# Semaphore thresholds of the expert, store and long-convolution loops rebased: an opening count of one for seven semaphores, and a first group of v_done counts from the projection

A Trainium2 kernel in raw Bass, reviewed for correctness before it was run.

## The reference

~~~python
import numpy as np
import jax
import jax.numpy as jnp
def _softmax(x, axis=-1):
    return jax.nn.softmax(x, axis=axis)
def _gelu(x):
    return jax.nn.gelu(x, approximate=True)
def _silu(x):
    return jax.nn.silu(x)
def _sigmoid(x):
    return jax.nn.sigmoid(x)
def _layernorm(x, axis=-1, eps=1e-05):
    m = jnp.mean(x, axis=axis, keepdims=True)
    v = jnp.var(x, axis=axis, keepdims=True)
    return (x - m) / jnp.sqrt(v + eps)
def _scatter_add(tgt, idx, src, axis=0):
    return tgt.at[idx].add(src)
def _segment_sum(src, seg, n):
    return jax.ops.segment_sum(src, seg, n)
kernel_name = 'mk_adaln_d1_jaxref_r8_b32f40'
def setup_inputs(seed: int=0):
    np.random.seed(seed)
    _w = jnp.asarray
    def _L0_attn_setup():
        import jax, jax.numpy as jnp
        import numpy as np
        EMB_DIM = 33
        FREQ = 10.0
        ORDER = 2
        def _hyena_filter(L, D, w1, b1, w2, b2, filt_bias, filt_decay):
            t = jnp.linspace(0.0, 1.0, L)[:, None]
            bands = jnp.linspace(0.0, EMB_DIM - 1.0, EMB_DIM)[None, :]
            pe = jnp.sin(t * bands * FREQ)
            h = jnp.sin(FREQ * (pe @ w1.T + b1)) @ w2.T + b2
            h = h.reshape(L, ORDER, D).transpose(1, 2, 0)
            t_window = jnp.linspace(0.0, 1.0, L)[None, None, :]
            decay = jnp.exp(-jnp.exp(filt_decay)[..., None] * t_window)
            h = h * decay + filt_bias[..., None]
            return h * (1.0 / L)
        def _depthwise_conv3(x, w, b):
            xp = jnp.pad(x, ((0, 0), (0, 0), (1, 1)))
            return w[:, 0, None] * xp[:, :, :-2] + w[:, 1, None] * xp[:, :, 1:-1] + w[:, 2, None] * xp[:, :, 2:] + b[:, None]
        key = jax.random.key(seed)
        ks = jax.random.split(key, 8)
        B, L, D = (2, 512, 128)
        OD = (ORDER + 1) * D
        std = 0.02
        return {'u': jax.random.normal(ks[0], (B, L, D), jnp.float32), 'w_in': jax.random.normal(ks[1], (OD, D), jnp.float32) * std, 'b_in': jnp.zeros((OD,), jnp.float32), 'conv_w': jax.random.normal(ks[2], (OD, 3), jnp.float32) * std, 'conv_b': jnp.zeros((OD,), jnp.float32), 'w1': jax.random.normal(ks[3], (64, EMB_DIM), jnp.float32) * std, 'b1': jnp.zeros((64,), jnp.float32), 'w2': jax.random.normal(ks[4], (ORDER * D, 64), jnp.float32) * std, 'b2': jnp.zeros((ORDER * D,), jnp.float32), 'filt_bias': jnp.zeros((ORDER, D), jnp.float32), 'filt_decay': jnp.ones((ORDER, D), jnp.float32) * -3.0, 'w_out': jax.random.normal(ks[5], (D, D), jnp.float32) * std, 'b_out': jnp.zeros((D,), jnp.float32)}
    _L0_attn_in = _L0_attn_setup()
    def _L0_ffn_setup():
        import jax, jax.numpy as jnp
        import numpy as np
        H = 128
        I = 64
        E = 32
        TOP_K = 6
        N_GROUP = 8
        TOPK_GROUP = 4
        SCALE = 2.5
        N_SHARED = 2
        SI = I * N_SHARED
        B, S = (2, 128)
        key = jax.random.key(seed)
        ks = jax.random.split(key, 8)
        x = jax.random.normal(ks[0], (B, S, H), jnp.float32)
        gate_weight = jax.random.normal(ks[1], (E, H), jnp.float32) * 0.02
        e_score_correction_bias = jax.random.normal(ks[2], (E,), jnp.float32) * 0.01
        experts_gate_up = jax.random.normal(ks[3], (E, 2 * I, H), jnp.float32) * 0.02
        experts_down = jax.random.normal(ks[4], (E, H, I), jnp.float32) * 0.02
        shared_gate_w = jax.random.normal(ks[5], (SI, H), jnp.float32) * 0.02
        shared_up_w = jax.random.normal(ks[6], (SI, H), jnp.float32) * 0.02
        shared_down_w = jax.random.normal(ks[7], (H, SI), jnp.float32) * 0.02
        return {'x': x, 'gate_weight': gate_weight, 'e_score_correction_bias': e_score_correction_bias, 'experts_gate_up': experts_gate_up, 'experts_down': experts_down, 'shared_gate_w': shared_gate_w, 'shared_up_w': shared_up_w, 'shared_down_w': shared_down_w}
    _L0_ffn_in = _L0_ffn_setup()
    _L0_c = _w((lambda *s: np.random.randn(*s).astype(np.float32) * 0.05)(4, 128))
    _L0_wmod = _w((lambda *s: np.random.randn(*s).astype(np.float32) * 0.05)(128, 6 * 128) * 128 ** (-0.5))
    _d = {'L0_attn_u': _L0_attn_in['u'], 'L0_attn_w_in': _L0_attn_in['w_in'], 'L0_attn_b_in': _L0_attn_in['b_in'], 'L0_attn_conv_w': _L0_attn_in['conv_w'], 'L0_attn_conv_b': _L0_attn_in['conv_b'], 'L0_attn_w1': _L0_attn_in['w1'], 'L0_attn_b1': _L0_attn_in['b1'], 'L0_attn_w2': _L0_attn_in['w2'], 'L0_attn_b2': _L0_attn_in['b2'], 'L0_attn_filt_bias': _L0_attn_in['filt_bias'], 'L0_attn_filt_decay': _L0_attn_in['filt_decay'], 'L0_attn_w_out': _L0_attn_in['w_out'], 'L0_attn_b_out': _L0_attn_in['b_out'], 'L0_ffn_gate_weight': _L0_ffn_in['gate_weight'], 'L0_ffn_e_score_correction_bias': _L0_ffn_in['e_score_correction_bias'], 'L0_ffn_experts_gate_up': _L0_ffn_in['experts_gate_up'], 'L0_ffn_experts_down': _L0_ffn_in['experts_down'], 'L0_ffn_shared_gate_w': _L0_ffn_in['shared_gate_w'], 'L0_ffn_shared_up_w': _L0_ffn_in['shared_up_w'], 'L0_ffn_shared_down_w': _L0_ffn_in['shared_down_w'], 'L0_c': _L0_c, 'L0_wmod': _L0_wmod}
    _x0 = _d['L0_attn_u']
    _d['L0_attn_u'] = jax.random.normal(jax.random.fold_in(jax.random.key(seed), 1), (4, 512, 128), dtype=_x0.dtype)
    del _x0
    return _d
def reference(L0_attn_u, L0_attn_w_in, L0_attn_b_in, L0_attn_conv_w, L0_attn_conv_b, L0_attn_w1, L0_attn_b1, L0_attn_w2, L0_attn_b2, L0_attn_filt_bias, L0_attn_filt_decay, L0_attn_w_out, L0_attn_b_out, L0_ffn_gate_weight, L0_ffn_e_score_correction_bias, L0_ffn_experts_gate_up, L0_ffn_experts_down, L0_ffn_shared_gate_w, L0_ffn_shared_up_w, L0_ffn_shared_down_w, L0_c, L0_wmod):
    def _L0_attn_ref(u, w_in, b_in, conv_w, conv_b, w1, b1, w2, b2, filt_bias, filt_decay, w_out, b_out):
        import jax, jax.numpy as jnp
        import numpy as np
        EMB_DIM = 33
        FREQ = 10.0
        ORDER = 2
        def _hyena_filter(L, D, w1, b1, w2, b2, filt_bias, filt_decay):
            t = jnp.linspace(0.0, 1.0, L)[:, None]
            bands = jnp.linspace(0.0, EMB_DIM - 1.0, EMB_DIM)[None, :]
            pe = jnp.sin(t * bands * FREQ)
            h = jnp.sin(FREQ * (pe @ w1.T + b1)) @ w2.T + b2
            h = h.reshape(L, ORDER, D).transpose(1, 2, 0)
            t_window = jnp.linspace(0.0, 1.0, L)[None, None, :]
            decay = jnp.exp(-jnp.exp(filt_decay)[..., None] * t_window)
            h = h * decay + filt_bias[..., None]
            return h * (1.0 / L)
        def _depthwise_conv3(x, w, b):
            xp = jnp.pad(x, ((0, 0), (0, 0), (1, 1)))
            return w[:, 0, None] * xp[:, :, :-2] + w[:, 1, None] * xp[:, :, 1:-1] + w[:, 2, None] * xp[:, :, 2:] + b[:, None]
        B, L, D = u.shape
        res = u @ w_in.T + b_in
        res = res.transpose(0, 2, 1)
        res = _depthwise_conv3(res, conv_w, conv_b)
        res = res.reshape(B, ORDER + 1, D, L)
        x = res[:, :-1]
        v = res[:, -1]
        h = _hyena_filter(L, D, w1, b1, w2, b2, filt_bias, filt_decay)
        n_fft = 2 * L
        for n in range(ORDER):
            v_fft = jnp.fft.rfft(v, n=n_fft, axis=-1)
            h_fft = jnp.fft.rfft(h[n], n=n_fft, axis=-1)
            y = jnp.fft.irfft(v_fft * h_fft, n=n_fft, axis=-1)[..., :L]
            v = y * x[:, n]
        return v.transpose(0, 2, 1) @ w_out.T + b_out
    def _L0_ffn_ref(x, gate_weight, e_score_correction_bias, experts_gate_up, experts_down, shared_gate_w, shared_up_w, shared_down_w):
        import jax, jax.numpy as jnp
        import numpy as np
        H = 128
        I = 64
        E = 32
        TOP_K = 6
        N_GROUP = 8
        TOPK_GROUP = 4
        SCALE = 2.5
        N_SHARED = 2
        SI = I * N_SHARED
        B, S = (2, 128)
        b, s, h = x.shape
        xf = x.reshape(-1, h)
        T = xf.shape[0]
        logits = xf.astype(jnp.float32) @ gate_weight.astype(jnp.float32).T
        scores = jax.nn.sigmoid(logits)
        sfc = scores + e_score_correction_bias[None, :]
        gs = E // N_GROUP
        group_scores = sfc.reshape(T, N_GROUP, gs).max(axis=-1)
        _, gidx = jax.lax.top_k(group_scores, TOPK_GROUP)
        gmask = jnp.zeros((T, N_GROUP), bool).at[jnp.arange(T)[:, None], gidx].set(True)
        smask = jnp.repeat(gmask, gs, axis=1)
        masked = jnp.where(smask, sfc, 0.0)
        _, topk_idx = jax.lax.top_k(masked, TOP_K)
        tw = jnp.take_along_axis(scores, topk_idx, axis=1)
        tw = tw / (tw.sum(-1, keepdims=True) + 1e-20)
        tw = (tw * SCALE).astype(xf.dtype)
        combine = jnp.zeros((T, E), xf.dtype).at[jnp.arange(T)[:, None], topk_idx].add(tw)
        def expert_step(acc, inp):
            gu, dn, c = inp
            g = xf @ gu[:I].T
            u = xf @ gu[I:].T
            o = jax.nn.silu(g) * u @ dn.T
            return (acc + c[:, None] * o, None)
        routed, _ = jax.lax.scan(expert_step, jnp.zeros_like(xf), (experts_gate_up, experts_down, combine.T))
        sh = jax.nn.silu(xf @ shared_gate_w.T) * (xf @ shared_up_w.T)
        shared_out = sh @ shared_down_w.T
        return (routed + shared_out).reshape(b, s, h)
    x = L0_attn_u
    mod = (_silu(L0_c) @ L0_wmod).reshape(L0_c.shape[0], 6, 1, -1)
    sa, ca, ga, sb, cb, gb = (mod[:, 0], mod[:, 1], mod[:, 2], mod[:, 3], mod[:, 4], mod[:, 5])
    ga = (2 * (ga >= 0) - 1) * jnp.maximum(jnp.abs(ga), 0.25)
    gb = (2 * (gb >= 0) - 1) * jnp.maximum(jnp.abs(gb), 0.25)
    h = _layernorm(x, axis=-1) * (1 + ca) + sa
    x = x + ga * _L0_attn_ref(h, L0_attn_w_in, L0_attn_b_in, L0_attn_conv_w, L0_attn_conv_b, L0_attn_w1, L0_attn_b1, L0_attn_w2, L0_attn_b2, L0_attn_filt_bias, L0_attn_filt_decay, L0_attn_w_out, L0_attn_b_out)
    h = _layernorm(x, axis=-1) * (1 + cb) + sb
    x = x + gb * _L0_ffn_ref(h, L0_ffn_gate_weight, L0_ffn_e_score_correction_bias, L0_ffn_experts_gate_up, L0_ffn_experts_down, L0_ffn_shared_gate_w, L0_ffn_shared_up_w, L0_ffn_shared_down_w)
    return x
_drawn_inputs = setup_inputs
def setup_inputs(seed=0):
    import zlib
    import numpy as np
    out = dict(_drawn_inputs(seed))
    spreads = {'L0_attn_b_in': (0.0, 0.8),
     'L0_attn_conv_b': (0.0, 0.8),
     'L0_attn_b1': (0.0, 0.8),
     'L0_attn_b2': (0.0, 0.8),
     'L0_attn_filt_bias': (0.0, 0.8),
     'L0_attn_filt_decay': (-3.0, 0.6),
     'L0_attn_b_out': (0.0, 0.34)}
    factors = {'L0_attn_w_in': 8.0,
     'L0_attn_conv_w': 8.0,
     'L0_attn_w1': 8.0,
     'L0_attn_w2': 8.0,
     'L0_attn_w_out': 8.0,
     'L0_ffn_gate_weight': 8.0,
     'L0_ffn_e_score_correction_bias': 8.0,
     'L0_ffn_experts_gate_up': 8.0,
     'L0_ffn_experts_down': 8.0,
     'L0_ffn_shared_gate_w': 8.0,
     'L0_ffn_shared_up_w': 8.0,
     'L0_ffn_shared_down_w': 8.0}
    for name, (base, spread) in spreads.items():
        noise = np.random.default_rng([zlib.crc32(name.encode()), seed]).standard_normal(out[name].shape)
        drawn = base * np.exp(spread * noise) if base else spread * noise
        out[name] = jnp.asarray(drawn.astype(out[name].dtype))
    for name, factor in factors.items():
        out[name] = (out[name] * factor).astype(out[name].dtype)
    return out
~~~

## The kernel before

This version passed the check below.

Parts that the change does not touch are left out, as marked.

~~~python
from contextlib import ExitStack
import concourse.bass as bass
import numpy as np
from concourse import mybir
F32 = mybir.dt.float32
F32R = mybir.dt.float32r
U32 = mybir.dt.uint32
ALU = mybir.AluOpType
ACT = mybir.ActivationFunctionType
AX_X = mybir.AxisListType.X
P = 128
B, L, D = 4, 512, 128
NJ = L // P
NT = B * NJ
ORDER = 2
GROUPS = ORDER + 1
EMB, HID = 33, 64
E, TOP_K, N_GROUP, TOPK_GROUP = 32, 6, 8, 4
GS = E // N_GROUP
ROUTED_SCALE = 2.5
INTER = 64
PAIRS = E // 2
NU = PAIRS + 1
EPS = 1e-5
MAX8 = 8
BIG = 3.0e38
FREQ = 10.0
ROUND = 1.5 * 2.0 ** 23
TWO_PI = (6.28125, 1.9340515136718750e-03, 1.2556659146298881e-06)
PI = 3.1415925
CHUNK = 2
def build(nc, io, out):
    ctx = ExitStack()
    with ctx:
        def sem(name):
            return ctx.enter_context(nc.semaphore(name))
        def sb(name, shape, dt=F32):
            return ctx.enter_context(nc.sbuf_tensor(name, shape, dt))
        def overlay(region, *groups):
            got, most = {}, 0
            for group in groups:
                with ExitStack() as inner:
                    words = 0
                    for name, shape, dt in group:
                        got[name] = inner.enter_context(nc.sbuf_tensor(name, shape, dt))
                        words += int(np.prod(shape[1:]))
                    most = max(most, words)
            sb(region, [P, most + 16])
            return got
        bank = [ctx.enter_context(nc.psum_tensor(f"bank{i}", [P, 512], F32)) for i in range(8)]
# ... lines 51 to 63 left out
        cols = sb("cols", [P, 15])
        conv_bias = sb("conv_bias", [P, GROUPS])
        consts = sb("consts", [P, 16])
        rows = sb("rows", [P, 672])
# ... lines 68 to 77 left out
        big = overlay(
            "region_spectra",
            [("dft_raw", [P, 2, NJ, L], F32), ("h_t", [P, B, L], F32), ("decay", [P, NJ, ORDER * D], F32),
             ("wmod", [P, 6 * D], F32)],
            [("y_hi", [P, 2, NJ, B * D], F32R), ("y_lo", [P, 2, NJ, B * D], F32R)],
# ... lines 83 to 87 left out
        mid = overlay(
            "region_gates",
            [("gates", [P, ORDER, B, L], F32)],
            [("xhat", [P, NT, D], F32), ("comb_t", [2 * E, NT * P], F32R)],
        )
# ... lines 93 to 103 left out
        filt = overlay(
            "region_filter",
            [("pos_t", [EMB + 1, L], F32), ("w1a", [EMB + 1, HID], F32), ("w2a", [HID + 1, ORDER * D], F32),
             ("w_in_t", [P, GROUPS * D], F32), ("wave", [HID + 1, L], F32)],
            [("filt_c", [P, ORDER, NJ, D], F32), ("filt_s", [P, ORDER, NJ, D], F32)],
            [("pick", [2 * E, PAIRS, P], F32R)],
        )
# ... lines 111 to 120 left out
        pos_t, w1a, w2a, w_in_t, wave = (filt[k] for k in ("pos_t", "w1a", "w2a", "w_in_t", "wave"))
        h_hi = tok_hi[:].rearrange("p j b d -> p (j b d)")[:, 0:NJ * ORDER * D].rearrange("p (j c) -> p j c", j=NJ)
        h_lo = tok_lo[:].rearrange("p j b d -> p (j b d)")[:, 0:NJ * ORDER * D].rearrange("p (j c) -> p j c", j=NJ)
        h_time = decay
        x_tiles = x[:].rearrange("p b j d -> p (b j) d")
# ... lines 126 to 128 left out
        SA, CA, GA, SB, CB, GB = range(6)
        DECAY, FBIAS, BOUT, CORR = slice(0, 256), slice(256, 512), slice(512, 640), slice(640, 672)
# ... lines 131 to 138 left out
        var_done, sd_done, xhat_done, xhat_t, h_t_done = (
            sem(n) for n in ("var_done", "sd_done", "xhat_done", "xhat_t", "h_t_done"))
        proj_mm, padded_done, mid_done, gates_done, v_done = (
            sem(n) for n in ("proj_mm", "padded_done", "mid_done", "gates_done", "v_done"))
        z_mm, angle_in, angle_done, wave_done, decay_done, h_mm, h_done, h_hi_done, h_lo_done, hs_mm, hs_used = (
            sem(n) for n in ("z_mm", "angle_in", "angle_done", "wave_done", "decay_done", "h_mm", "h_done",
# ... lines 145 to 150 left out
        attn_mm, x1_done, h2_done, h2_hi_done, h2_lo_done, logits_mm, scores_done, comb_done, comb_tr, comb_t_done = (
            sem(n) for n in ("attn_mm", "x1_done", "h2_done", "h2_hi_done", "h2_lo_done", "logits_mm", "scores_done",
                             "comb_done", "comb_tr", "comb_t_done"))
        gate_mm, up_mm, weight_mm, down_mm, silu_done, gated_done, act_done, act_hi_done, act_lo_done = (
            sem(n) for n in ("gate_mm", "up_mm", "weight_mm", "down_mm", "silu_done", "gated_done", "act_done",
                             "act_hi_done", "act_lo_done"))
        moe_done, moe_tr, out_done, stored = (sem(n) for n in ("moe_done", "moe_tr", "out_done", "stored"))
        dve_chain, act_chain = sem("dve_chain"), sem("act_chain")
        block = ctx.enter_context(nc.Block())
# ... lines 160 to 162 left out
        def _(sp):
            sp.dma_start(c_t[:], io["c_t"]).then_inc(mod_in, 16)
            sp.dma_start(wmod[:], io["wmod"]).then_inc(mod_in, 16)
            sp.dma_start(w1a[:], io["w1a"]).then_inc(filt_in, 16)
            sp.dma_start(pos_t[:], io["pos_t"]).then_inc(filt_in, 16)
            sp.dma_start(w2a[:], io["w2a"]).then_inc(filt_in, 16)
            sp.dma_start(ident[:], io["ident"]).then_inc(proj_in, 16)
            sp.dma_start(w_in_t[:], io["w_in_t"]).then_inc(proj_in, 16)
            sp.dma_start(cols[:], io["cols"]).then_inc(proj_in, 16)
            sp.dma_start(w_out_t[:], io["w_out_t"]).then_inc(proj_in, 16)
            for b in range(B):
                sp.dma_start(x[:, b], io["x"][b].rearrange("(j p) d -> p j d", p=P)).then_inc(x_in[b], 16)
            sp.dma_start(rows[:], io["rows"].rearrange("(a n) -> a n", a=1).to_broadcast([P, 672])).then_inc(const_in, 16)
            sp.dma_start(consts[:], io["consts"]).then_inc(const_in, 16)
            for i in range(2):
                sp.dma_start(dft_raw[:, i], io["dft"][:, i]).then_inc(dft_in[i], 16)
            sp.dma_start(gate_w_t[:], io["gate_w_t"]).then_inc(late_in, 16)
            for q in range(n_chunks):
                a, z = chunk_units(q)
                if q >= 2:
                    sp.wait_ge(w_lo_done, q - 1)
                sp.dma_start(w_stage[:, q % 2, 0:z - a], io["w_experts"][:, a:z]).then_inc(w_in_sem[q % 2], 16)
            sp.wait_ge(inv_mm, ORDER * B)
            sp.dma_start(pick_raw[:], io["pick"]).then_inc(pick_in, 16)
            with sp.Fori(0, B) as b:
                sp.wait_ge(out_done, b + 1)
                sp.dma_start(out[bass.ds(b, 1)].rearrange("o (j p) d -> p (o j) d", p=P), out_tok[:]).then_inc(stored, 16)
            sp.wait_ge(stored, 16 * B)
        @block.gpsimd
        def _(pool):
            for i in range(2):
                pool.wait_ge(dft_hi_done, i + 1)
                nc.gpsimd.tensor_tensor(dft_lo[:, i], dft_raw[:, i], dft_hi[:, i].bitcast(F32),
                                        ALU.subtract).then_inc(dft_lo_done, 1)
            for q in range(n_chunks):
                a, z = chunk_units(q)
                pool.wait_ge(w_hi_done, q + 1)
                nc.gpsimd.tensor_tensor(w_lo[:, a:z], w_stage[:, q % 2, 0:z - a], w_hi[:, a:z].bitcast(F32),
                                        ALU.subtract).then_inc(w_lo_done, 1)
            with pool.Fori(0, ORDER) as n:
                for kt in range(NJ):
                    for part in range(2):
                        pool.wait_ge(y_hi_done, 8 * n + 2 * kt + part + 1)
                        nc.gpsimd.tensor_tensor(y_lo[:, part, kt], y[:, kt % 2, part],
                                                y_hi[:, part, kt].bitcast(F32), ALU.subtract).then_inc(y_lo_done, 1)
            for b in range(B):
                pool.wait_ge(h2_hi_done, b + 1)
                nc.gpsimd.tensor_tensor(h2_lo[:, b], h2[:, b], h2_hi[:, b].bitcast(F32),
                                        ALU.subtract).then_inc(h2_lo_done, 1)
            with pool.Fori(0, B) as b:
                for u in range(NU):
                    pool.wait_ge(act_hi_done, NU * b + u + 1)
                    nc.gpsimd.tensor_tensor(act_lo[:, u % 3], act[:, u % 2], act_hi[:, u % 3].bitcast(F32),
                                            ALU.subtract).then_inc(act_lo_done, 1)
        @block.scalar
        def _(act_e):
            sc = nc.scalar
            act_e.wait_ge(mod_in, 32)
            sc.activation(silu_c[:], c_t[:], ACT.Silu).then_inc(silu_c_done, 1)
            act_e.wait_ge(z_mm, 1)
            sc.activation(angle[:], bank[6][0:HID, :], ACT.Copy, scale=FREQ).then_inc(angle_in, 1)
            act_e.wait_ge(angle_done, 1)
            sc.activation(wave[0:HID], angle[:], ACT.Sin).then_inc(wave_done, 1)
            act_e.wait_ge(const_in, 32)
            sc.activation(rows[:, DECAY], rows[:, DECAY], ACT.Exp).then_inc(act_chain, 1)
            act_e.wait_ge(act_chain, 1)
            for j in range(NJ):
                sc.activation(decay[:, j], rows[:, DECAY], ACT.Exp, scale=consts[:, j:j + 1]).then_inc(decay_done, 1)
            act_e.wait_ge(var_done, 1)
            sc.activation(sd[:], var_eps[:], ACT.Sqrt).then_inc(sd_done, 1)
            for i in range(2):
                act_e.wait_ge(dft_in[i], 16)
                sc.activation(dft_hi[:, i], dft_raw[:, i], ACT.Copy).then_inc(dft_hi_done, 1)
            act_e.wait_ge(mod_done, 1)
            for b in range(B):
                act_e.wait_ge(xhat_t, b + 1)
                sc.activation(h_t[:, b], bank[b % 2][:], ACT.Identity, bias=modT[:, SA, b:b + 1],
                              scale=modT[:, CA, b:b + 1]).then_inc(h_t_done, 1)
            act_e.wait_ge(zero_done, 1)
            for m in range(GROUPS * B):
                g, b = (GROUPS - 1, m) if m < B else ((m - B) // B, m % B)
                dst = v[:, b] if g == GROUPS - 1 else gates[:, g, b]
                act_e.wait_ge(proj_mm, m + 1)
                if m >= 2:
                    act_e.wait_ge(gates_done, m - 1)
                sc.activation(padded[:, m % 2, 1:L + 1], bank[2 + m % 4][:], ACT.Identity,
                              bias=cols[:, g:g + 1]).then_inc(padded_done, 1)
                sc.activation(dst, bank[2 + m % 4][:], ACT.Identity, bias=conv_bias[:, g:g + 1],
                              scale=cols[:, 6 + g:7 + g]).then_inc(mid_done, 1)
            act_e.wait_ge(h_done, 1)
            sc.activation(h_hi, h_time[:], ACT.Copy).then_inc(h_hi_done, 1)
            for q in range(n_chunks):
                a, z = chunk_units(q)
                act_e.wait_ge(w_in_sem[q % 2], 16 * (q // 2 + 1))
                sc.activation(w_hi[:, a:z], w_stage[:, q % 2, 0:z - a], ACT.Copy).then_inc(w_hi_done, 1)
            with act_e.Fori(0, ORDER) as n:
                for b in range(B):
                    act_e.wait_ge(v_t, 4 * n + b + 1)
                    sc.activation(tok_hi[:, :, b], bank[b % 2][:].rearrange("p (j d) -> p j d", j=NJ),
                                  ACT.Copy).then_inc(tok_hi_done, 1)
                for kt in range(NJ):
                    for part in range(2):
                        act_e.wait_ge(y_done, 8 * n + 2 * kt + part + 1)
                        sc.activation(y_hi[:, part, kt], y[:, kt % 2, part], ACT.Copy).then_inc(y_hi_done, 1)
            act_e.wait_ge(pick_in, 16)
            sc.activation(pick[:], pick_raw[:], ACT.Copy).then_inc(pick_done, 1)
            act_e.wait_ge(var_done, 2)
            sc.activation(sd[:], var_eps[:], ACT.Sqrt).then_inc(sd_done, 1)
            for b in range(B):
                act_e.wait_ge(xhat_t, B + b + 1)
                sc.activation(h2[:, b], bank[b % 2][:], ACT.Identity, bias=modT[:, SB, b:b + 1],
                              scale=modT[:, CB, b:b + 1]).then_inc(h2_done, 1)
                act_e.wait_ge(h2_done, b + 1)
                sc.activation(h2_hi[:, b], h2[:, b], ACT.Copy).then_inc(h2_hi_done, 1)
            act_e.wait_ge(logits_mm, 1)
            sc.activation(scores[:].rearrange("p t e -> p (t e)"), bank[2][:], ACT.Sigmoid).then_inc(scores_done, 1)
            for b in range(B):
                act_e.wait_ge(comb_tr, b + 1)
                sc.activation(comb_t[:, b * L:(b + 1) * L], bank[4 + b % 2][0:2 * E, :], ACT.Copy).then_inc(comb_t_done, 1)
            with act_e.Fori(0, B) as b:
                for u in range(NU + 1):
                    if u < NU:
                        act_e.wait_ge(gate_mm, NU * b + u + 1)
                        if u == 0:
                            act_e.wait_ge(act_done, NU * b)
                        if u >= 2:
                            act_e.wait_ge(gated_done, PAIRS * b + u - 1)
                        sc.activation(silu_g[:, u % 2], bank[u % 2][:], ACT.Silu).then_inc(silu_done, 1)
                    if u >= 1:
                        d = u - 1
                        act_e.wait_ge(act_done, NU * b + d + 1)
                        if d == 0:
                            act_e.wait_ge(down_mm, NU * b)
                        if d >= 3:
                            act_e.wait_ge(down_mm, NU * b + d - 2)
                        sc.activation(act_hi[:, d % 3], act[:, d % 2], ACT.Copy).then_inc(act_hi_done, 1)
                act_e.wait_ge(down_mm, NU * b + NU)
                act_e.wait_ge(moe_tr, b)
                sc.activation(moe_t[:], bank[6][:], ACT.Copy, scale=modT[:, GB, bass.ds(b, 1)]).then_inc(moe_done, 1)
        @block.vector
        def _(dve):
            ve = nc.vector
            chain = [0]
            def link(ins):
                chain[0] += 1
                ins.then_inc(dve_chain, 1)
                dve.wait_ge(dve_chain, chain[0])
            def norm_stats(done):
                link(ve.tensor_scalar(var_eps[:], mv[:, :, 1], EPS, None, ALU.add))
                ve.tensor_copy(newton[:], var_eps[:]).then_inc(var_done, 1)
                dve.wait_ge(sd_done, done)
                link(ve.reciprocal(rstd[:], sd[:]))
                link(ve.tensor_tensor(newton[:], rstd[:], rstd[:], ALU.mult))
                link(ve.tensor_tensor(newton[:], newton[:], var_eps[:], ALU.mult))
                link(ve.tensor_scalar(newton[:], newton[:], -0.5, 1.5, ALU.mult, ALU.add))
                link(ve.tensor_tensor(rstd[:], rstd[:], newton[:], ALU.mult))
            def normalise():
# ... lines 320 to 356 left out
            ga_flat = ga[:].rearrange("p b d -> p (b d)")
            sign_flat = ga_sign[:].rearrange("p b d -> p (b d)")
            link(ve.tensor_scalar(sign_flat, bank[7][:], 0.0, 2.0, ALU.is_ge, ALU.mult))
            link(ve.tensor_scalar(sign_flat, sign_flat, -1.0, None, ALU.add))
            link(ve.tensor_tensor(ga_flat, bank[7][:], sign_flat, ALU.mult))
            link(ve.scalar_tensor_tensor(ga_flat, ga_flat, 0.25, sign_flat, ALU.max, ALU.mult))
            dve.wait_ge(const_in, 32)
            ve.tensor_tensor(w_out_g[:], ga[:], w_out_t[:].unsqueeze(1).to_broadcast([P, B, D]), ALU.mult)
            link(ve.tensor_tensor(ga[:], ga[:], rows[:, BOUT].unsqueeze(1).to_broadcast([P, B, D]), ALU.mult))
            for b in range(B):
                last = ve.tensor_tensor(x[:, b], x[:, b], ga[:, b].unsqueeze(1).to_broadcast([P, NJ, D]), ALU.add)
            last.then_inc(ga_done, 1)
            for m in range(GROUPS * B):
                g, b = (GROUPS - 1, m) if m < B else ((m - B) // B, m % B)
                dst = v[:, b] if g == GROUPS - 1 else gates[:, g, b]
                dve.wait_ge(mid_done, m + 1)
                link(ve.scalar_tensor_tensor(dst, padded[:, m % 2, 0:L], cols[:, 3 + g:4 + g], dst, ALU.mult, ALU.add))
                last = ve.scalar_tensor_tensor(dst, padded[:, m % 2, 2:L + 2], cols[:, 9 + g:10 + g], dst,
                                               ALU.mult, ALU.add)
                last.then_inc(gates_done, 1)
            for j in range(NJ):
                dve.wait_ge(h_mm, j // 2 + 1)
                dve.wait_ge(decay_done, j + 1)
                link(ve.tensor_tensor(h_time[:, j], bank[6 + j // 2][:, (j % 2) * 256:(j % 2 + 1) * 256], decay[:, j],
                                      ALU.mult))
                last = ve.tensor_tensor(h_time[:, j], h_time[:, j], rows[:, FBIAS], ALU.add)
            last.then_inc(h_done, 1)
            dve.wait_ge(h_hi_done, 1)
            ve.tensor_tensor(h_lo, h_time[:], h_hi.bitcast(F32), ALU.subtract).then_inc(h_lo_done, 1)
            for kt in range(NJ):
                dve.wait_ge(hs_mm, kt + 1)
                hc, hs = bank[6 + kt % 2][:, 0:256], bank[6 + kt % 2][:, 256:512]
                cos, sin, neg = (consts[:, 4 * i + kt:4 * i + kt + 1] for i in (1, 2, 3))
                dst_c = filt_c[:, :, kt]
                dst_s = filt_s[:, :, kt]
                two = lambda a: a.rearrange("p (n d) -> p n d", n=ORDER)
                ve.tensor_scalar(dst_c, two(hc), cos, None, ALU.mult)
                link(ve.tensor_scalar(dst_s, two(hs), cos, None, ALU.mult))
                ve.scalar_tensor_tensor(dst_c, two(hs), sin, dst_c, ALU.mult, ALU.add)
                ve.scalar_tensor_tensor(dst_s, two(hc), neg, dst_s, ALU.mult, ALU.add).then_inc(hs_used, 1)
            dve.wait_ge(hs_used, NJ)
            with dve.Fori(0, ORDER) as n:
                for b in range(B):
                    dve.wait_ge(tok_hi_done, 4 * n + b + 1)
# ... lines 401 to 421 left out
                for b in range(B):
                    dve.wait_ge(inv_mm, 4 * n + b + 1)
                    ve.tensor_tensor(v[:, b], bank[6 + b % 2][:], gates[:, bass.ds(n, 1), b].rearrange("p o l -> p (o l)"),
                                     ALU.mult).then_inc(v_done, 1)
            for b in range(B):
                dve.wait_ge(attn_mm, b + 1)
# ... lines 428 to 452 left out
            link(ve.tensor_scalar(group_in[:], group_left[:, :, 0:N_GROUP], -BIG, None, ALU.is_equal))
            for s in range(GS):
                last = ve.copy_predicated(masked[:, :, s:E:GS], group_in[:].bitcast(U32), biased[:, :, s:E:GS])
            link(last)
            for t in range(NT):
                last = ve.max(top8[:, t], masked[:, t])
            link(last)
            for t in range(NT):
                last = ve.match_replace(left[:, t], top8[:, t], masked[:, t], -BIG)
            link(last)
            link(ve.tensor_scalar(left[:, :, 0:E], left[:, :, 0:E], -BIG, None, ALU.is_equal))
            link(ve.tensor_tensor(scores[:], scores[:], left[:, :, 0:E], ALU.mult))
            link(ve.tensor_reduce(weight_sum[:], scores[:], AX_X, ALU.add))
            link(ve.tensor_scalar(weight_sum[:], weight_sum[:], 1e-20, None, ALU.add))
            link(ve.reciprocal(weight_sum[:], weight_sum[:]))
            link(ve.tensor_tensor(scores[:], scores[:], weight_sum[:].unsqueeze(2).to_broadcast([P, NT, E]), ALU.mult))
            link(ve.tensor_scalar(scores[:], scores[:], ROUTED_SCALE, None, ALU.mult))
            link(ve.tensor_copy(comb[:, :, 0], scores[:]))
            ve.tensor_tensor(comb[:, :, 1], scores[:], comb[:, :, 0].bitcast(F32), ALU.subtract).then_inc(comb_done, 1)
            with dve.Fori(0, B) as b:
                for u in range(NU + 1):
                    if u < NU:
                        dve.wait_ge(silu_done, NU * b + u + 1)
                        dve.wait_ge(up_mm, NU * b + u + 1)
                    if u < PAIRS:
                        if u == 0:
                            dve.wait_ge(act_done, NU * b)
                        if u >= 2:
                            dve.wait_ge(act_done, NU * b + u - 1)
                        ve.tensor_tensor(gated[:, u % 2], bank[2 + u % 2][:], silu_g[:, u % 2],
                                         ALU.mult).then_inc(gated_done, 1)
                    if 1 <= u <= PAIRS:
                        d = u - 1
                        dve.wait_ge(gated_done, PAIRS * b + d + 1)
                        dve.wait_ge(weight_mm, PAIRS * b + d + 1)
                        if d == 0:
                            dve.wait_ge(act_lo_done, NU * b)
                        if d >= 2:
                            dve.wait_ge(act_lo_done, NU * b + d - 1)
                        ve.tensor_tensor(act[:, d % 2], bank[4 + d % 2][:], gated[:, d % 2],
                                         ALU.mult).then_inc(act_done, 1)
                    if u == PAIRS:
                        dve.wait_ge(act_lo_done, NU * b + u - 1)
                        ve.tensor_tensor(act[:, u % 2], bank[2 + u % 2][:], silu_g[:, u % 2],
                                         ALU.mult).then_inc(act_done, 1)
                dve.wait_ge(moe_tr, b + 1)
                dve.wait_ge(stored, 16 * b)
                ve.tensor_tensor(out_tok[:].rearrange("p j d -> p (j d)"), bank[7][:],
                                 x[:, bass.ds(b, 1)].rearrange("p o j d -> p (o j d)"), ALU.add).then_inc(out_done, 1)
        @block.tensor
        def _(pe):
            te = nc.tensor
            def three(dst, stat, mov, start, stop):
                (sh, sl), (mh, ml) = stat, mov
                te.matmul(dst, sl, mh, start=start, stop=False)
                te.matmul(dst, sh, ml, start=False, stop=False)
                return te.matmul(dst, sh, mh, start=False, stop=stop)
            def halves(hi, lo, *at):
                return hi[at], lo[at]
            pe.wait_ge(mod_in, 32)
            pe.wait_ge(silu_c_done, 1)
            for m in range(6):
                last = te.matmul(bank[6][:, m * B:(m + 1) * B], wmod[:, m * D:(m + 1) * D], silu_c[:], start=True, stop=True)
            last.then_inc(mod_mm, 1)
            pe.wait_ge(rep_done, 1)
            for b in range(B):
                last = te.matmul(bank[7][:, b * D:(b + 1) * D], silu_rep[:, b], wmod[:, GA * D:(GA + 1) * D],
                                 start=True, stop=True)
            last.then_inc(ga_mm, 1)
            pe.wait_ge(filt_in, 48)
            pe.wait_ge(mod_done, 1)
            te.matmul(bank[6][0:HID, :], w1a[:], pos_t[:], start=True, stop=True).then_inc(z_mm, 1)
            pe.wait_ge(proj_in, 64)
            def turn_norm(first):
                for b in range(B):
                    pe.wait_ge(xhat_done, first * B + b + 1)
                    if b >= 2:
                        pe.wait_ge(h2_done if first else h_t_done, b - 1)
                    for j in range(NJ):
                        last = te.transpose(bank[b % 2][:, j * P:(j + 1) * P], xhat[:, b * NJ + j], ident[:])
                    last.then_inc(xhat_t, 1)
            turn_norm(0)
            for m in range(GROUPS * B):
                g, b = (GROUPS - 1, m) if m < B else ((m - B) // B, m % B)
                if m < B:
                    pe.wait_ge(h_t_done, b + 1)
                else:
                    pe.wait_ge(mid_done, m - 3)
                te.matmul(bank[2 + m % 4][:], w_in_t[:, g * D:(g + 1) * D], h_t[:, b], start=True,
                          stop=True).then_inc(proj_mm, 1)
            pe.wait_ge(wave_done, 1)
            pe.wait_ge(zero_done, 1)
            pe.wait_ge(ga_done, 1)
            for j in range(NJ):
                last = te.matmul(bank[6 + j // 2][:, (j % 2) * 256:(j % 2 + 1) * 256], wave[:, j * P:(j + 1) * P], w2a[:],
                                 start=True, stop=True)
                if j % 2:
                    last.then_inc(h_mm, 1)
            pe.wait_ge(h_lo_done, 1)
            pe.wait_ge(dft_lo_done, 2)
            for kt in range(NJ):
                if kt >= 2:
                    pe.wait_ge(hs_used, kt - 1)
                for part in range(2):
                    for j in range(NJ):
                        last = three(bank[6 + kt % 2][:, part * 256:(part + 1) * 256],
                                     halves(dft_hi, dft_lo, slice(None), part, j, slice(kt * P, (kt + 1) * P)),
                                     (h_hi[:, j], h_lo[:, j]), j == 0, j == NJ - 1)
                last.then_inc(hs_mm, 1)
            pe.wait_ge(hs_used, NJ)
            pe.wait_ge(gates_done, GROUPS * B)
            with pe.Fori(0, ORDER) as n:
                for b in range(B):
                    pe.wait_ge(v_done, 4 * n)
                    if b >= 2:
                        pe.wait_ge(tok_lo_done, 4 * n + b - 1)
                    for j in range(NJ):
                        last = te.transpose(bank[b % 2][:, j * P:(j + 1) * P], v[:, b, j * P:(j + 1) * P], ident[:])
                    last.then_inc(v_t, 1)
                pe.wait_ge(tok_lo_done, 4 * n + 4)
                for kt in range(NJ):
                    if kt >= 2:
                        pe.wait_ge(y_done, 8 * n + 2 * kt - 2)
                    for part in range(2):
                        for j in range(NJ):
                            last = three(bank[2 + 2 * (kt % 2) + part][:],
                                         halves(dft_hi, dft_lo, slice(None), part, j, slice(kt * P, (kt + 1) * P)),
                                         halves(tok_hi, tok_lo, slice(None), j), j == 0, j == NJ - 1)
                        last.then_inc(spec_mm, 1)
                for b in range(B):
                    if b >= 2:
                        pe.wait_ge(v_done, 4 * n + b - 1)
                    for kt in range(NJ):
                        for part in range(2):
                            if b == 0:
                                pe.wait_ge(y_lo_done, 8 * n + 2 * kt + part + 1)
                            last = three(bank[6 + b % 2][:], halves(y_hi, y_lo, slice(None), part, kt, slice(b * D, (b + 1) * D)),
                                         halves(dft_hi, dft_lo, slice(None), part, kt), kt + part == 0,
                                         kt + part == NJ)
                    last.then_inc(inv_mm, 1)
            pe.wait_ge(ga_done, 1)
            for b in range(B):
                pe.wait_ge(v_done, ORDER * B - B + b + 1)
                for j in range(NJ):
                    last = te.matmul(bank[2 + b][:, j * D:(j + 1) * D], v[:, b, j * P:(j + 1) * P], w_out_g[:, b],
                                     start=True, stop=True)
                last.then_inc(attn_mm, 1)
            turn_norm(1)
            pe.wait_ge(late_in, 16)
            for b in range(B):
                pe.wait_ge(h2_done, b + 1)
                for j in range(NJ):
                    t = b * NJ + j
                    last = te.matmul(bank[2][:, t * E:(t + 1) * E], h2[:, b, j * P:(j + 1) * P], gate_w_t[:],
                                     start=True, stop=True)
            last.then_inc(logits_mm, 1)
            pe.wait_ge(comb_done, 1)
            for b in range(B):
                if b >= 2:
                    pe.wait_ge(comb_t_done, b - 1)
                for j in range(NJ):
                    last = te.transpose(bank[4 + b % 2][0:2 * E, j * P:(j + 1) * P],
                                        comb[:, b * NJ + j].rearrange("p a e -> p (a e)").bitcast(F32), ident[:])
                last.then_inc(comb_tr, 1)
            pe.wait_ge(comb_t_done, B)
            pe.wait_ge(h2_lo_done, B)
            pe.wait_ge(w_lo_done, n_chunks)
            pe.wait_ge(pick_done, 1)
            LAG = 2
            with pe.Fori(0, B) as b:
                tokens = (h2_hi[:, bass.ds(b, 1)].rearrange("p o l -> p (o l)"),
                          h2_lo[:, bass.ds(b, 1)].rearrange("p o l -> p (o l)"))
                for u in range(NU + LAG):
                    if u < NU:
                        if u == 0:
                            pe.wait_ge(act_done, NU * b)
                        if u >= 2:
                            pe.wait_ge(silu_done, NU * b + u - 1)
                        three(bank[u % 2][:], halves(w_hi, w_lo, slice(None), u, 0), tokens, True, True).then_inc(gate_mm, 1)
                        if u >= 2:
                            pe.wait_ge(act_done, NU * b + u - 1)
                            pe.wait_ge(gated_done, PAIRS * b + u - 1)
                        three(bank[2 + u % 2][:], halves(w_hi, w_lo, slice(None), u, 1), tokens, True, True).then_inc(up_mm, 1)
                    if u < PAIRS:
                        te.matmul(bank[4 + u % 2][:], pick[:, u],
                                  comb_t[:, bass.ds(b * L, L)], start=True, stop=True).then_inc(weight_mm, 1)
                    if u >= LAG:
                        d = u - LAG
                        if d == 0:
                            pe.wait_ge(moe_done, b)
                        pe.wait_ge(act_lo_done, NU * b + d + 1)
                        three(bank[6][:], halves(w_hi, w_lo, slice(None), d, 2), (act_hi[:, d % 3], act_lo[:, d % 3]),
                              d == 0, d == NU - 1).then_inc(down_mm, 1)
                pe.wait_ge(moe_done, b + 1)
                pe.wait_ge(out_done, b)
                for j in range(NJ):
                    last = te.transpose(bank[7][:, j * P:(j + 1) * P], moe_t[:, j * P:(j + 1) * P], ident[:])
                last.then_inc(moe_tr, 1)
def kernel(**inputs):
    import numpy as _np
    import concourse.bacc as _bacc
    from concourse import mybir as _mybir
    from concourse.bass_utils import run_bass_kernel_spmd as _run
    g = {k.replace("L0_", ""): _np.asarray(a) for k, a in inputs.items()}
    f = _np.float32
    t = (_np.arange(L, dtype=f) / f(L - 1)).astype(f)
    pos = _np.sin(((t[:, None] * _np.arange(EMB, dtype=f)[None]) * f(FREQ)).astype(_np.float64))
    k = _np.arange(L)
    angle = _np.pi * ((2 * k[:, None] + 1) * (2 * k[None] + 1) % (8 * L)) / (4 * L)
    dft = _np.stack([_np.cos(angle), _np.sin(angle)]).reshape(2, NJ, P, L).transpose(2, 0, 1, 3)
    phi = (_np.pi * (2 * k + 1) / (4 * L)).reshape(NJ, P).T
    consts = _np.concatenate([-t.reshape(NJ, P).T] + [a / L ** 2 for a in (_np.cos(phi), _np.sin(phi), -_np.sin(phi))], 1)
    by_group = lambda a: a.reshape(GROUPS, D).T
    cols = _np.concatenate([by_group(g["attn_b_in"])] + [by_group(g["attn_conv_w"][:, i]) for i in range(3)]
                           + [by_group(g["attn_conv_b"])], 1)
# ... lines 668 to 670 left out
    arrays = {
# ... lines 672 to 679 left out
        "gate_w_t": g["ffn_gate_weight"].T, "pick": _np.tile(_np.repeat(_np.eye(E, dtype=f), INTER, 1), (2, 1)).reshape(2 * E, PAIRS, P),
# ... lines 681 to 684 left out
    for name, a in arrays.items():
        feed[f"in_{name}"] = _np.ascontiguousarray(a)
        args[name] = nc.dram_tensor(f"in_{name}", a.shape, _mybir.dt.from_np(a.dtype), kind="ExternalInput").ap()
    out = nc.dram_tensor("out_0", (B, L, D), _mybir.dt.float32, kind="ExternalOutput").ap()
# ... lines 689 to 692 left out
~~~

## The change

The change aims to leave no wait in the rolled expert loop with a threshold of zero on its first trip. Seven semaphores get one opening increment (`READY`) from the engine that owns them, and every wait on them is raised by the same amount. The projection's four `v` tiles now count on `v_done` instead of `gates_done`. Each transpose of the long-convolution loop can then wait for exactly its own tile, `4 * n + b + 1`, on both trips.

~~~diff
--- before.py
+++ after.py
@@ -27,8 +27,9 @@
 FREQ = 10.0
 ROUND = 1.5 * 2.0 ** 23
 TWO_PI = (6.28125, 1.9340515136718750e-03, 1.2556659146298881e-06)
 PI = 3.1415925
+READY = 1
 CHUNK = 2
 def build(nc, io, out):
     ctx = ExitStack()
     with ctx:
@@ -183,12 +184,13 @@
                     sp.wait_ge(w_lo_done, q - 1)
                 sp.dma_start(w_stage[:, q % 2, 0:z - a], io["w_experts"][:, a:z]).then_inc(w_in_sem[q % 2], 16)
             sp.wait_ge(inv_mm, ORDER * B)
             sp.dma_start(pick_raw[:], io["pick"]).then_inc(pick_in, 16)
+            nc.sync.sem_inc(stored, READY)
             with sp.Fori(0, B) as b:
-                sp.wait_ge(out_done, b + 1)
+                sp.wait_ge(out_done, READY + b + 1)
                 sp.dma_start(out[bass.ds(b, 1)].rearrange("o (j p) d -> p (o j) d", p=P), out_tok[:]).then_inc(stored, 16)
-            sp.wait_ge(stored, 16 * B)
+            sp.wait_ge(stored, READY + 16 * B)
         @block.gpsimd
         def _(pool):
             for i in range(2):
                 pool.wait_ge(dft_hi_done, i + 1)
@@ -208,8 +210,9 @@
             for b in range(B):
                 pool.wait_ge(h2_hi_done, b + 1)
                 nc.gpsimd.tensor_tensor(h2_lo[:, b], h2[:, b], h2_hi[:, b].bitcast(F32),
                                         ALU.subtract).then_inc(h2_lo_done, 1)
+            nc.gpsimd.sem_inc(act_lo_done, READY)
             with pool.Fori(0, B) as b:
                 for u in range(NU):
                     pool.wait_ge(act_hi_done, NU * b + u + 1)
                     nc.gpsimd.tensor_tensor(act_lo[:, u % 3], act[:, u % 2], act_hi[:, u % 3].bitcast(F32),
@@ -243,9 +246,9 @@
                 g, b = (GROUPS - 1, m) if m < B else ((m - B) // B, m % B)
                 dst = v[:, b] if g == GROUPS - 1 else gates[:, g, b]
                 act_e.wait_ge(proj_mm, m + 1)
                 if m >= 2:
-                    act_e.wait_ge(gates_done, m - 1)
+                    act_e.wait_ge(*((v_done, m - 1) if m - 2 < B else (gates_done, m - 1 - B)))
                 sc.activation(padded[:, m % 2, 1:L + 1], bank[2 + m % 4][:], ACT.Identity,
                               bias=cols[:, g:g + 1]).then_inc(padded_done, 1)
                 sc.activation(dst, bank[2 + m % 4][:], ACT.Identity, bias=conv_bias[:, g:g + 1],
                               scale=cols[:, 6 + g:7 + g]).then_inc(mid_done, 1)
@@ -278,27 +281,28 @@
             sc.activation(scores[:].rearrange("p t e -> p (t e)"), bank[2][:], ACT.Sigmoid).then_inc(scores_done, 1)
             for b in range(B):
                 act_e.wait_ge(comb_tr, b + 1)
                 sc.activation(comb_t[:, b * L:(b + 1) * L], bank[4 + b % 2][0:2 * E, :], ACT.Copy).then_inc(comb_t_done, 1)
+            sc.sem_inc(moe_done, READY)
             with act_e.Fori(0, B) as b:
                 for u in range(NU + 1):
                     if u < NU:
                         act_e.wait_ge(gate_mm, NU * b + u + 1)
                         if u == 0:
-                            act_e.wait_ge(act_done, NU * b)
+                            act_e.wait_ge(act_done, READY + NU * b)
                         if u >= 2:
                             act_e.wait_ge(gated_done, PAIRS * b + u - 1)
                         sc.activation(silu_g[:, u % 2], bank[u % 2][:], ACT.Silu).then_inc(silu_done, 1)
                     if u >= 1:
                         d = u - 1
-                        act_e.wait_ge(act_done, NU * b + d + 1)
+                        act_e.wait_ge(act_done, READY + NU * b + d + 1)
                         if d == 0:
-                            act_e.wait_ge(down_mm, NU * b)
+                            act_e.wait_ge(down_mm, READY + NU * b)
                         if d >= 3:
-                            act_e.wait_ge(down_mm, NU * b + d - 2)
+                            act_e.wait_ge(down_mm, READY + NU * b + d - 2)
                         sc.activation(act_hi[:, d % 3], act[:, d % 2], ACT.Copy).then_inc(act_hi_done, 1)
-                act_e.wait_ge(down_mm, NU * b + NU)
-                act_e.wait_ge(moe_tr, b)
+                act_e.wait_ge(down_mm, READY + NU * b + NU)
+                act_e.wait_ge(moe_tr, READY + b)
                 sc.activation(moe_t[:], bank[6][:], ACT.Copy, scale=modT[:, GB, bass.ds(b, 1)]).then_inc(moe_done, 1)
         @block.vector
         def _(dve):
             ve = nc.vector
@@ -372,9 +376,9 @@
                 dve.wait_ge(mid_done, m + 1)
                 link(ve.scalar_tensor_tensor(dst, padded[:, m % 2, 0:L], cols[:, 3 + g:4 + g], dst, ALU.mult, ALU.add))
                 last = ve.scalar_tensor_tensor(dst, padded[:, m % 2, 2:L + 2], cols[:, 9 + g:10 + g], dst,
                                                ALU.mult, ALU.add)
-                last.then_inc(gates_done, 1)
+                last.then_inc(v_done if m < B else gates_done, 1)
             for j in range(NJ):
                 dve.wait_ge(h_mm, j // 2 + 1)
                 dve.wait_ge(decay_done, j + 1)
                 link(ve.tensor_tensor(h_time[:, j], bank[6 + j // 2][:, (j % 2) * 256:(j % 2 + 1) * 256], decay[:, j],
@@ -468,36 +472,38 @@
             link(ve.tensor_tensor(scores[:], scores[:], weight_sum[:].unsqueeze(2).to_broadcast([P, NT, E]), ALU.mult))
             link(ve.tensor_scalar(scores[:], scores[:], ROUTED_SCALE, None, ALU.mult))
             link(ve.tensor_copy(comb[:, :, 0], scores[:]))
             ve.tensor_tensor(comb[:, :, 1], scores[:], comb[:, :, 0].bitcast(F32), ALU.subtract).then_inc(comb_done, 1)
+            ve.sem_inc(act_done, READY)
+            ve.sem_inc(out_done, READY)
             with dve.Fori(0, B) as b:
                 for u in range(NU + 1):
                     if u < NU:
                         dve.wait_ge(silu_done, NU * b + u + 1)
                         dve.wait_ge(up_mm, NU * b + u + 1)
                     if u < PAIRS:
                         if u == 0:
-                            dve.wait_ge(act_done, NU * b)
+                            dve.wait_ge(act_done, READY + NU * b)
                         if u >= 2:
-                            dve.wait_ge(act_done, NU * b + u - 1)
+                            dve.wait_ge(act_done, READY + NU * b + u - 1)
                         ve.tensor_tensor(gated[:, u % 2], bank[2 + u % 2][:], silu_g[:, u % 2],
                                          ALU.mult).then_inc(gated_done, 1)
                     if 1 <= u <= PAIRS:
                         d = u - 1
                         dve.wait_ge(gated_done, PAIRS * b + d + 1)
                         dve.wait_ge(weight_mm, PAIRS * b + d + 1)
                         if d == 0:
-                            dve.wait_ge(act_lo_done, NU * b)
+                            dve.wait_ge(act_lo_done, READY + NU * b)
                         if d >= 2:
-                            dve.wait_ge(act_lo_done, NU * b + d - 1)
+                            dve.wait_ge(act_lo_done, READY + NU * b + d - 1)
                         ve.tensor_tensor(act[:, d % 2], bank[4 + d % 2][:], gated[:, d % 2],
                                          ALU.mult).then_inc(act_done, 1)
                     if u == PAIRS:
-                        dve.wait_ge(act_lo_done, NU * b + u - 1)
+                        dve.wait_ge(act_lo_done, READY + NU * b + u - 1)
                         ve.tensor_tensor(act[:, u % 2], bank[2 + u % 2][:], silu_g[:, u % 2],
                                          ALU.mult).then_inc(act_done, 1)
-                dve.wait_ge(moe_tr, b + 1)
-                dve.wait_ge(stored, 16 * b)
+                dve.wait_ge(moe_tr, READY + b + 1)
+                dve.wait_ge(stored, READY + 16 * b)
                 ve.tensor_tensor(out_tok[:].rearrange("p j d -> p (j d)"), bank[7][:],
                                  x[:, bass.ds(b, 1)].rearrange("p o j d -> p (o j d)"), ALU.add).then_inc(out_done, 1)
         @block.tensor
         def _(pe):
@@ -559,12 +565,12 @@
                                      halves(dft_hi, dft_lo, slice(None), part, j, slice(kt * P, (kt + 1) * P)),
                                      (h_hi[:, j], h_lo[:, j]), j == 0, j == NJ - 1)
                 last.then_inc(hs_mm, 1)
             pe.wait_ge(hs_used, NJ)
-            pe.wait_ge(gates_done, GROUPS * B)
+            pe.wait_ge(gates_done, ORDER * B)
             with pe.Fori(0, ORDER) as n:
                 for b in range(B):
-                    pe.wait_ge(v_done, 4 * n)
+                    pe.wait_ge(v_done, 4 * n + b + 1)
                     if b >= 2:
                         pe.wait_ge(tok_lo_done, 4 * n + b - 1)
                     for j in range(NJ):
                         last = te.transpose(bank[b % 2][:, j * P:(j + 1) * P], v[:, b, j * P:(j + 1) * P], ident[:])
@@ -580,9 +586,9 @@
                                          halves(tok_hi, tok_lo, slice(None), j), j == 0, j == NJ - 1)
                         last.then_inc(spec_mm, 1)
                 for b in range(B):
                     if b >= 2:
-                        pe.wait_ge(v_done, 4 * n + b - 1)
+                        pe.wait_ge(v_done, 4 * n + B + b - 1)
                     for kt in range(NJ):
                         for part in range(2):
                             if b == 0:
                                 pe.wait_ge(y_lo_done, 8 * n + 2 * kt + part + 1)
@@ -591,9 +597,9 @@
                                          kt + part == NJ)
                     last.then_inc(inv_mm, 1)
             pe.wait_ge(ga_done, 1)
             for b in range(B):
-                pe.wait_ge(v_done, ORDER * B - B + b + 1)
+                pe.wait_ge(v_done, ORDER * B + b + 1)
                 for j in range(NJ):
                     last = te.matmul(bank[2 + b][:, j * D:(j + 1) * D], v[:, b, j * P:(j + 1) * P], w_out_g[:, b],
                                      start=True, stop=True)
                 last.then_inc(attn_mm, 1)
@@ -618,34 +624,36 @@
             pe.wait_ge(h2_lo_done, B)
             pe.wait_ge(w_lo_done, n_chunks)
             pe.wait_ge(pick_done, 1)
             LAG = 2
+            te.sem_inc(down_mm, READY)
+            te.sem_inc(moe_tr, READY)
             with pe.Fori(0, B) as b:
                 tokens = (h2_hi[:, bass.ds(b, 1)].rearrange("p o l -> p (o l)"),
                           h2_lo[:, bass.ds(b, 1)].rearrange("p o l -> p (o l)"))
                 for u in range(NU + LAG):
                     if u < NU:
                         if u == 0:
-                            pe.wait_ge(act_done, NU * b)
+                            pe.wait_ge(act_done, READY + NU * b)
                         if u >= 2:
                             pe.wait_ge(silu_done, NU * b + u - 1)
                         three(bank[u % 2][:], halves(w_hi, w_lo, slice(None), u, 0), tokens, True, True).then_inc(gate_mm, 1)
                         if u >= 2:
-                            pe.wait_ge(act_done, NU * b + u - 1)
+                            pe.wait_ge(act_done, READY + NU * b + u - 1)
                             pe.wait_ge(gated_done, PAIRS * b + u - 1)
                         three(bank[2 + u % 2][:], halves(w_hi, w_lo, slice(None), u, 1), tokens, True, True).then_inc(up_mm, 1)
                     if u < PAIRS:
                         te.matmul(bank[4 + u % 2][:], pick[:, u],
                                   comb_t[:, bass.ds(b * L, L)], start=True, stop=True).then_inc(weight_mm, 1)
                     if u >= LAG:
                         d = u - LAG
                         if d == 0:
-                            pe.wait_ge(moe_done, b)
-                        pe.wait_ge(act_lo_done, NU * b + d + 1)
+                            pe.wait_ge(moe_done, READY + b)
+                        pe.wait_ge(act_lo_done, READY + NU * b + d + 1)
                         three(bank[6][:], halves(w_hi, w_lo, slice(None), d, 2), (act_hi[:, d % 3], act_lo[:, d % 3]),
                               d == 0, d == NU - 1).then_inc(down_mm, 1)
-                pe.wait_ge(moe_done, b + 1)
-                pe.wait_ge(out_done, b)
+                pe.wait_ge(moe_done, READY + b + 1)
+                pe.wait_ge(out_done, READY + b)
                 for j in range(NJ):
                     last = te.transpose(bank[7][:, j * P:(j + 1) * P], moe_t[:, j * P:(j + 1) * P], ident[:])
                 last.then_inc(moe_tr, 1)
 def kernel(**inputs):
~~~

## The check

The check is the build for the chip, then a run in the instruction-level simulator with its race detector on. The run must end, and the outputs must be finite and agree with the reference within bounds. The ways it can end:

A. it passes
B. a data race: two accesses to the same memory (SBUF, PSUM or DRAM) that nothing orders, a PSUM bank conflict among them
C. a semaphore race: a wait that different increments can meet, or an increment or clear that is not ordered with a wait and can change what the wait sees
D. deadlock or hang: instructions wait on each other for ever, whether the build finds the cycle, the simulator stops, or the run times out
E. NaN or inf turns up in an output or on the way
F. wrong values: finite, but they differ from the reference by more than the check allows
G. a read of memory that was never written or still holds another tile's data, or an access out of bounds
H. the build refuses the kernel: no space, an operand or instruction that the hardware rules do not allow, or a check of the builder such as low-precision accumulation
I. the chip stops the program with an error

## The review, before the run

The riskiest part is the recount of `v_done` and `gates_done`, because it loosens an existing wait as well as shifting numbers.

**Counts on v_done.** DVE adds 4 in the projection (`v_done if m < B else gates_done`) and 4 per trip of `Fori(0, ORDER)`, 12 in all. `gates_done` ends at 8.
- ACT's reuse of `padded[:, m % 2]` needs tile m-2. For m = 2..5 it waits for `v_done` 1..4, tiles 0..3. For m = 6..11 it waits for `gates_done` 1..6, tiles 4..9. This matches the old `m - 1`.
- PE's `gates_done, ORDER * B` is 8, all gate tiles. It still carries DVE's gate writes through PE and `inv_mm` back to DVE's read of `gates`.
- The inverse waits for `4 * n + B + b - 1`. At n=0, b=2 that is 5, the first product out of bank 6. At n=1, b=3 it is 10, the product of b=1 out of bank 7.
- The output projection waits for `ORDER * B + b + 1`, 9..12, which is the second trip's tile b.

**Loosened wait.** At n=1, PE now transposes `v[:, 0]` at `v_done` 5 instead of after all four products.
- Banks 0 and 1 are free, since `tok_lo_done, 4 * n + 4` was passed in trip 0.
- ACT can rewrite `tok_hi` earlier. `v_done` 5 follows `inv_mm` 1, which follows all eight `y_lo_done`, and so `y_done` and `spec_mm`.
- Banks 6 and 7 are rewritten by trip 1's inverse. By then PE has waited for `v_done` 8 at b=3, so trip 0's last reads are over.
- Banks 2 to 5 were released by the `y_lo_done` waits of trip 0.
- `y_hi` and `y_lo` are rewritten only after DVE's next `y_done`. DVE reaches that after waiting for `inv_mm` 4.

**The seven rebased semaphores.** Each visible wait was matched with its producer.
- `act_done`: DVE, 17 per trip; waits in ACT, DVE and PE all carry `READY`.
- `act_lo_done`: Pool; three waits in DVE and one in PE are shifted.
- `down_mm` and `moe_tr`: PE; ACT's four waits and DVE's `READY + b + 1` are shifted.
- `moe_done`: ACT; both PE waits are shifted.
- `out_done`: DVE; the waits of SP and PE are shifted.
- `stored`: SP's opening count plus 16 per store; DVE waits for 1, 17, 33, 49 and SP for 65.

No unshifted wait on any of them is visible. Untouched ones such as `gated_done` and `silu_done` keep thresholds of at least 1.

**Meaning of the opening increment.** The Trainium skill's PSUM page says a sequencer increment does not show that earlier engine work completed. Nothing here relies on that. A wait for `READY` alone stands where the old wait was for zero, and real producers are waited for separately. Each opening increment precedes its engine's own increments in program order, so later ones cannot satisfy it in its place.

**Deadlock.** The opening increments sit before the loops, behind waits that already had to pass. DVE's follow `comb_done`; PE's follow `pick_done`; Pool's follows the `h2_lo` loop; ACT's follows `comb_t`; SP's follows `inv_mm` 8. None depends on the expert loop. At n=0 the transposes need `v_done` 1..4, all from the projection.

**Least trusted place.** `nc.sync.sem_inc(stored, READY)` mixes a count of 1 into a DMA semaphore. The Trainium skill's DMA page advises a dedicated semaphore that is 0 at first use, with waits at multiples of 16. Arithmetically it is sound. The first store is issued only after `out_done` reaches 2, which follows DVE's wait for `stored` 1. Stores are then serial: 17 needs the opening count and one whole store. A refusal by a builder check is the remaining risk.

`READY + NU * b` needs a plain integer added on the left of a loop value; `NU * b` already multiplies one from the left. Omitted DVE lines might wait on `v_done` or `gates_done`, but the surrounding `inv_mm` and `attn_mm` waits already order the data.

Shapes, dtypes, arithmetic and buffers are unchanged, so numerics should match the passing version.

Chances: A 0.82, B 0.04, C 0.05, D 0.03, E 0.01, F 0.01, G 0.01, H 0.03, I 0.00.

Forecast: A

## The result

The version passed the check.

## Which parts matter

Each of these was run through the same check:

- the change without its part at lines 293 to 472 (from `act_e.wait_ge(act_done, NU * b + d + 1)`) of the kernel before: deadlocked ("DeadlockException: Deadlock detected! / simulate(): machine quiescent with 52 timeline(s) still parked — deadlock: /   core 0 I-112: parked on SemWait { wait: SyncWait { sync_type: semaphore, id: 144, ant_name: Some("w_hi_done"), wait_mode: sem_ge_imm, wait_value: Some(1), wait_reg: None }, receive_overhead_ns: 35 }")
- the change without its part at lines 479 to 499 (from `dve.wait_ge(act_done, NU * b)`) of the kernel before: failed with a data race ("RaceCondition: Single-core race (core 0) / WRITE(act) without proper synchronization with prior op READ(act) which is Pool instruction #51, but this WRITE is only synchronized with Pool instructions through #50. / Prior Instruction I-245 :  PL TensorTensor wait:S[act_hi_done]>=R[Pool_tmp_242] out=[dt.float32r@act_lo_set+1024:[[1536, 128], [1, 512]]] in=[dt.float32@act_set:[[1024, 128], [1, 512]], dt.float32@act_hi_set+1024:[[1536, 128], [1, 512]]] op=AluOpType.subtract  update:S[act_lo_done]++1")
- the change without its part at lines 622 to 647 (from `with pe.Fori(0, B) as b:`) of the kernel before: read memory that it had not written, or went out of bounds ("RuntimeError: Attempt to read data for sbuf tensor act_hi (id: 42) accessed memory that's potentially conflicting with /   - y_hi (line 46, ")

## Why

The version holds because each recount reaches every engine that waits on the semaphore. Three runs, each with one stretch of the change left out, fail in three ways.

**v_done and gates_done.** DVE's `last.then_inc(v_done if m < B else gates_done, 1)` and ACT's `act_e.wait_ge(*((v_done, m - 1) if m - 2 < B else (gates_done, m - 1 - B)))` must agree. The first run puts DVE's projection counts back on `gates_done`, and it deadlocked. Its line range also covers most of ACT's shifts in the expert loop and DVE's opening increments of `act_done` and `out_done`, but these stand later in code order than the hang.

In code order, ACT's projection loop stands before its `w_hi` copies, and DVE's projection loop stands before its `Fori(0, ORDER)`. At m = 2 ACT waits for `v_done` 1. With that part reverted, the only visible increments of `v_done` lie in DVE's later loop. DVE is held at its own m = 2, waiting for `mid_done` 3, which ACT has not reached. The printed wait for `w_hi_done` 1 matches Pool's `pool.wait_ge(w_hi_done, q + 1)` at q = 0: a bystander behind ACT. Only one of the 52 parked timelines is printed, so the rest is counted from code.

The other `v_done` thresholds were not removed separately. The inverse's `4 * n + B + b - 1` keeps bank 6 safe. Left at `4 * n + b - 1`, trip 0 at b = 2 would ask for 1, which the projection alone meets, and PE could overwrite bank 6 before DVE's product for b = 0 has read it (not run).

**act_lo_done in DVE.** The second run drops DVE's shifts while Pool's opening count stays, so each DVE wait on `act_lo_done` is met one Pool instruction early. The detector says so: the write is ordered "only" through #50, one short of #51.

The printed addresses are `act` slot 0 and `act_lo` slot 2, so u is 2, 8 or 14. For the ordinary writes, PE covers the gap. DVE at step u waits for `up_mm`, and PE issued that matmul after waiting for `act_lo_done` of d = u - 3, the very read that frees the slot.

The write under `if u == PAIRS` lacks this cover. It fills slot 0 for unit 16 and needs Pool's read of unit 14, while PE has only waited for unit 13. There `dve.wait_ge(act_lo_done, READY + NU * b + u - 1)` is the sole order. So the code points to u = 14.

**act_lo_done and down_mm in PE.** The third run drops PE's shifts and its two opening increments. At u = 2, d = 0 of the first trip, PE then waits for `act_lo_done` 1, which Pool's opening count alone meets. ACT still waits for `down_mm` 1 before writing `act_hi`, and without the opening count only that down matmul can raise it. PE must therefore read `act_hi` first, and the tool reports a read of `act_hi` "potentially conflicting with" `y_hi`. In the full version, PE's opening count lets ACT write, and `READY + NU * b + d + 1` makes PE wait for Pool's real result.

**stored and out_done.** The first store needs `out_done` 2, which follows DVE's wait for `stored` 1. Stores are serial, so 17, 33, 49 and 65 each need the opening count and whole stores. No opening increment was removed by itself: DVE's went with the first run, PE's with the third, and SP's, Pool's and ACT's were in no run.

The evidence does not settle the `v_done` thresholds one by one, nor the waits in lines left out; for those there is the pass as a whole.

## On a chip

The Trainium skill's DMA page says a DMA semaphore must be dedicated and 0 at its first DMA use, with waits at multiples of 16. `nc.sync.sem_inc(stored, READY)` and the waits at 1, 17, 33, 49 and 65 depart from that; the count adds up in the code, but that does not lift the rule, and nothing shown runs it on a chip.

## The review in hindsight

The forecast was right. The deciding step was "Each visible wait was matched with its producer", together with the slot-by-slot count of `v_done` over both trips. The first, second and third runs each break some of those matches. The remark that a wait for `READY` alone stands where the old wait was for zero, with real producers waited for separately, also holds up.

Naming `stored` as the least trusted place was reasonable: it departs from the rule under On a chip, though no run touches `stored` alone. The weakness is at `act_lo_done`, where two of the runs fail.

The review listed that semaphore as "three waits in DVE and one in PE are shifted" without asking which of them stand alone. Counting slots would have shown it: in DVE, the wait under `if u == PAIRS` is the only order against Pool's read of unit 14, while the others are also covered through PE's `up_mm`. In PE, at d = 0 of the first trip, the `act_lo_done` wait is the only guard against reading slot 0 of `act_hi` before it is written.

## What to carry to other kernels

When a semaphore gets an opening count, raise every wait on it in every engine by the same amount; for a DMA semaphore, the Trainium skill's DMA page asks that it be left at 0 until its first DMA, though `stored` here passed the check with an opening count. One engine left behind has its waits met one step early, which showed here as a race in DVE and, with PE's own opening counts dropped too, as a read of `act_hi` in PE before it was written.
When increments move from one semaphore to another, move the waits with them; the half-moved form deadlocked here, and the printed wait was on a bystander.
Look hardest at the first trip and the last special step of a pipelined loop, where a wait that other engines usually back up may be the only order.
